# A change to a kernel

A Trainium2 kernel in raw Bass. Each change is traced through the code before it is run; then its result is given, and at the end why.

## The inputs

The reference program's inputs, by name, type and shape:

~~~text
x: float32 [3125, 48]
src: int32 [100000]
dst: int32 [100000]
edge_attr_40: float32 [100000, 40]
edge_type_8: int32 [100000]
edge_weight: float32 [100000]
edge_weight1: float32 [100000, 1]
node_type_119: int32 [3125]
node_vec: float32 [3125]
L0_gnn_Wq: float32 [4, 48, 48]
L0_gnn_gq: float32 [4, 48]
L0_gnn_bq: float32 [4, 48]
L0_gnn_Wk: float32 [4, 48, 48]
L0_gnn_gk: float32 [4, 48]
L0_gnn_bk: float32 [4, 48]
L0_gnn_Wm: float32 [4, 48, 48]
L0_gnn_Wu: float32 [4, 96, 48]
L0_gnn_go: float32 [4, 48]
L0_gnn_bo: float32 [4, 48]
L0_gnn_F1W: float32 [40, 48]
L0_gnn_F1b: float32 [48]
L0_gnn_F2W: float32 [48, 48]
L0_gnn_F2b: float32 [48]
L0_gnn_gn: float32 [48]
L0_gnn_bn: float32 [48]
L0_gnn_emb: float32 [119, 32]
L0_gnn_adapt: float32 [32, 32]
L3_gnn_weight1: float32 [8, 48, 48]
L3_gnn_weight2: float32 [8, 48, 48]
L3_gnn_bias1: float32 [48]
L3_gnn_bias2: float32 [48]
~~~

## The kernel

This version passes the check below. Parts that the changes do not touch are left out, as marked.

~~~python
import math
from contextlib import ExitStack
import numpy as np
import concourse.bass as bass
import concourse.mybir as mybir
F32 = mybir.dt.float32
BF16 = mybir.dt.bfloat16
F16 = mybir.dt.float16
I32 = mybir.dt.int32
ALU = mybir.AluOpType
ACT = mybir.ActivationFunctionType
X = mybir.AxisListType.X
P = 128
N = 3125
E = 100000
H = 48
# ... lines 17 to 20 left out
NB = -(-N // P)
TAIL = N - (NB - 1) * P
EP = 125
ET = E // EP
PAIRS = NB * NB
# ... lines 26 to 36 stand in the diff
SW = H + 1
SPB = 10
class Chain:
    def __init__(self, engine, sem, base=0):
        self.engine, self.sem, self.base, self.n = engine, sem, base, 0
    def note(self, instruction):
        self.n += 1
        instruction.then_inc(self.sem, 1)
    def step(self, instruction):
        self.note(instruction)
        self.engine.wait_ge(self.sem, self.base + self.n)
def sort_edges(nc, mem, io):
    KT = 20
    RT = 8
# ... lines 51 to 53 left out
    FR = 12
    with ExitStack() as ctx:
        def sb(name, shape, dt):
            return ctx.enter_context(nc.sbuf_tensor(name, shape, dt))
        def ps(name, shape, dt=F32):
            return ctx.enter_context(nc.psum_tensor(name, shape, dt))
        def sem(name):
            return ctx.enter_context(nc.semaphore(name))
        sblk = sb("sblk", [EP, ET], F32)
        dblk = sb("dblk", [EP, ET], F32)
        key = sb("key", [EP, ET], F16)
# ... lines 65 to 69 left out
        def sb(name, shape, dt):
            return inner.enter_context(nc.sbuf_tensor(name, shape, dt))
# ... lines 72 to 80 left out
        turn = sb("turn", [EP, ET], F32)
        fill = sb("fill", [P, FR, RW], F32)
# ... lines 83 to 91 left out
        before = sb("before", [NB, 1], F32)
        base = sb("base", [NB, NB], F32)
# ... lines 94 to 97 left out
        s_in = sem("s_in")
        s_fill = sem("s_fill")
        s_filled = sem("s_filled")
        s_const = sem("s_const")
        s_dve = sem("s_dve")
# ... lines 103 to 111 left out
        def inner_ps(name, shape, dt=F32):
# ... lines 113 to 116 left out
        TS = [(0, 512), (512, 512), (1024, T - 1024)]
        with nc.Block() as block:
            @block.sync
            def _(sp):
                for tile, name in ((src_i, "src"), (dst_i, "dst"), (typ_i, "edge_type_8")):
# ... lines 122 to 128 stand in the diff
                sp.wait_ge(s_filled, 16 * (T // FR))
            @block.gpsimd
            def _(pool):
                nc.gpsimd.memset(fill[:], 0.0).then_inc(s_fill, 1)
# ... lines 133 to 138 stand in the diff
                nc.gpsimd.iota(iota_t[:], [[1, T]], base=0, channel_multiplier=0,
                               allow_small_or_imprecise_dtypes=True).then_inc(s_const, 1)
                nc.gpsimd.memset(zero_n[:], 0.0).then_inc(s_const, 1)
            @block.scalar
            def _(act):
                act.wait_ge(s_turn, 1)
                nc.scalar.activation(sine, turn[:], ACT.Sin, scale=SIN_SCALE).then_inc(s_sine, 1)
# ... lines 146 to 152 left out
            def _(pe):
                def count(i, first=False):
# ... lines 155 to 166 left out
                nc.tensor.matmul(psc[0][:, 0:1], mem["upper"][0:NB, 0:NB], rows[:],
                                 start=True, stop=True).then_inc(s_before, 1)
# ... lines 169 to 260 left out
                    ch.step(v.tensor_copy(mem["sblk_t"][:, a:a + w], sb_ps[:, c, 0:w]))
        inner.close()
        def sb(name, shape, dt):
            return ctx.enter_context(nc.sbuf_tensor(name, shape, dt))
        rec = sb("rec", [EP, 2, RT, RW], F32)
# ... lines 266 to 293 left out
        with nc.Block() as block:
# ... lines 295 to 321 left out
            def _(act):
                with act.Fori(0, RSTEPS // 2) as i:
                    for b in range(2):
                        act.wait_ge(s_turned, 2 * i + b + 1)
                        nc.scalar.copy(ohbT[:, b, :, 0:EP], turned[b][:, :, 0:EP]).then_inc(s_evac, 1)
# ... lines 327 to 346 left out
            def _(dve):
                v = nc.vector
                dve.wait_ge(s_zero, 1)
                def places(i, first=False):
                    STEPS = 20
                    for b in range(2):
# ... lines 353 to 355 left out
                        iota = iota25[:].unsqueeze(1).to_broadcast([EP, RT, NB])
# ... lines 357 to 383 left out
                        dve.sem_inc(s_place, 1)
# ... lines 385 to 388 left out
def constants(nc, mem):
    with nc.sbuf_tensor("diff", [P, P], F32) as diff, nc.semaphore("s_diff") as s_diff, \
            nc.semaphore("s_made") as s_made, nc.Block() as block:
        @block.gpsimd
        def _(pool):
            nc.gpsimd.iota(diff[:], [[1, P]], base=0, channel_multiplier=-1,
                           allow_small_or_imprecise_dtypes=True).then_inc(s_diff, 1)
            for name in ("iota",):
                nc.gpsimd.iota(mem[name][:], [[1, P]], base=0, channel_multiplier=0,
                               allow_small_or_imprecise_dtypes=True).then_inc(s_diff, 1)
        @block.vector
        def _(dve):
            dve.wait_ge(s_diff, 2)
            for name in ("ident_bf", "ident_hf", "ident"):
# ... lines 403 to 411 stand in the diff
            return ctx.enter_context(nc.sbuf_tensor(name, shape, dt))
        is_last = sb("is_last", [1, T])
        spare = sb("spare", [1, T])
        real = sb("real", [1, T])
        entry = sb("entry", [1, T])
        dblk = sb("dblk_t", [1, T])
# ... lines 418 to 423 stand in the diff
        where = mem["where"]
        def by_group(row):
            return row[:].rearrange("o (g j) -> o g j", j=G)
        with nc.Block() as block:
            @block.gpsimd
            def _(pool):
                nc.gpsimd.iota(spare[:], [[0, T // SPARE], [1, SPARE]], base=PAIRS, channel_multiplier=0,
                               allow_small_or_imprecise_dtypes=True).then_inc(s_iota, 1)
            @block.vector
            def _(dve):
                v = nc.vector
                ch = Chain(dve, s_tab)
                ch.note(v.memset(where[:], 0))
                ch.note(v.memset(mem["keep"][:, 0:1], 0.0))
# ... lines 438 to 443 stand in the diff
                dve.wait_ge(s_iota, 1)
                ch.step(v.tensor_tensor(entry[:], pair, spare[:], ALU.subtract))
                ch.step(v.tensor_tensor(entry[:], entry[:], real[:], ALU.mult))
                ch.step(v.tensor_tensor(entry[:], entry[:], spare[:], ALU.add))
                ch.step(v.tensor_copy(mem["entry"][:], entry[:]))
                ch.step(v.scalar_tensor_tensor(dblk[:], mem["sblk_t"][0:1, :], -float(NB), pair, ALU.mult, ALU.add))
# ... lines 450 to 462 left out
def load_records(nc, mem, engine, rec, s_rec, s_free, i, first):
    for b in range(2):
        if not first:
            engine.wait_ge(s_free, 2 * i + b - 1)
        engine.dma_start(rec[:, b], mem["REC_G"][bass.ds(2 * i + b, 1)].rearrange("g p w -> p (g w)")
                         ).then_inc(s_rec[b], 16)
def adjacency(nc, mem):
    with ExitStack() as ctx:
        def sb(name, shape, dt=F32):
            return ctx.enter_context(nc.sbuf_tensor(name, shape, dt))
        def ps(name, shape, dt=F32):
            return ctx.enter_context(nc.psum_tensor(name, shape, dt))
        def sem(name):
            return ctx.enter_context(nc.semaphore(name))
        rec = sb("a_rec", [P, 2, G * RW])
# ... lines 478 to 482 left out
        sums = [ps(f"a_sums{b}", [P, G, 2 * P]) for b in range(2)]
# ... lines 484 to 494 left out
        with nc.Block() as block:
            @block.gpsimd
            def _(pool):
                load_records(nc, mem, pool, rec, s_rec, s_hot, 0, True)
                with pool.Fori(1, HALF) as i:
                    load_records(nc, mem, pool, rec, s_rec, s_hot, i, False)
# ... lines 501 to 553 left out
            def _(dve):
# ... lines 555 to 572 left out
                def add_up(i, b, first=False):
# ... lines 574 to 576 left out
                    for j in range(G):
                        t = i * (2 * G) + b * G + j
                        slot = b * G + j
# ... lines 580 to 591 left out
def scratch(nc):
    def dram(name, shape, dt=F32):
        return nc.dram_tensor(name, shape, dt, kind="Internal").ap()
    mem = {}
    mem["REC"] = dram("REC", [T * P, RW])
    mem["REC_G"] = mem["REC"].rearrange("(g p r) w -> g p (r w)", p=P, r=G)
    mem["OHT"] = dram("OHT", [NG, P, G * 2 * P], BF16)
    mem["H2"] = dram("H2", [NB * P, RELS * H])
# ... lines 600 to 606 stand in the diff
class Room:
    def __init__(self, nc, ctx, prefix):
        self.nc, self.ctx, self.prefix, self.sems = nc, ctx, prefix, []
        ctx.callback(self.clear)
    def sb(self, name, shape, dt=F32):
        return self.ctx.enter_context(self.nc.sbuf_tensor(self.prefix + name, shape, dt))
    def ps(self, name, shape, dt=F32):
        return self.ctx.enter_context(self.nc.psum_tensor(self.prefix + name, shape, dt))
    def sem(self, name):
        self.sems.append(self.nc.alloc_semaphore(self.prefix + name))
        return self.sems[-1]
# ... lines 618 to 640 stand in the diff
    return ap.unsqueeze(2).to_broadcast([P, NB, w])
def per_feature(ap):
    return ap.unsqueeze(1).to_broadcast([P, NB, H])
# ... lines 644 to 652 left out
        self.count = 0
def norm(nc, dve, ch, sc, out, x, g=None, b=None):
    wide = g is None
    down = 2.0 ** -32 if wide else 1.0
    most = float(np.finfo(np.float32).max) * down * down
# ... lines 658 to 667 left out
    v.tensor_scalar(sc.var[:], sc.var[:], 1.0 / H, 1e-5 * down * down, ALU.mult, ALU.add).then_inc(sc.s_var, 1)
# ... lines 669 to 677 left out
def norm_root(nc, act, sc, n):
    act.wait_ge(sc.s_var, n)
    nc.scalar.activation(sc.root[:], sc.var[:], ACT.Sqrt).then_inc(sc.s_root, 1)
def in_thirds(v, ch, table, row, at, width, x, rest):
    w = x.shape[-1]
    parts = [table[:].rearrange("p (c r) -> p c r", r=row)[:, :, k * width + at:k * width + at + w] for k in range(3)]
    ch.step(v.tensor_copy(parts[0], x))
    ch.step(v.tensor_tensor(rest, x, parts[0], ALU.subtract))
    ch.step(v.tensor_copy(parts[1], rest))
    ch.step(v.tensor_tensor(parts[2], rest, parts[1], ALU.subtract))
# ... lines 688 to 694 left out
def copy_turned(nc, act, xT, w, banks, s_turned, s_copied):
    for q in range(-(-NB // 4)):
        n = min(4, NB - 4 * q) * P
        act.wait_ge(s_turned, q + 1)
        nc.scalar.copy(xT[0:w, 4 * q * P:4 * q * P + n], banks[q % 2][0:w, 0:n]).then_inc(s_copied, 1)
QUADS = -(-NB // 4)
def start_nodes(nc, mem, io):
    for name, shape, dt in (("h", [P, NB, H], F32), ("x", [P, NB, H], F32), ("mult", [P, NB], F32),
# ... lines 703 to 710 stand in the diff
        z = room.sb("z", [P, NB], I32)
        ei = room.sb("ei", [P, NB, GD])
        eiT = room.sb("eiT", [GD, NB * P])
        gd = room.sb("gd", [P, NB, 81])
        rest = room.sb("rest", [P, NB, 81])
# ... lines 716 to 718 left out
        s_turned, s_copied, s_ej, s_dve, s_clip, s_log = (
            room.sem(n) for n in ("s_turned", "s_copied", "s_ej", "s_dve", "s_clip", "s_log"))
# ... lines 721 to 759 left out
            def _(act):
                act.wait_ge(s_clip, 1)
                nc.scalar.activation(mem["logm"][:], clipped[:], ACT.Ln).then_inc(s_log, 1)
                copy_turned(nc, act, eiT, GD, banks, s_turned, s_copied)
# ... lines 764 to 780 left out
                v.tensor_scalar(clipped[:], mem["mult"][:], 1.0, None, ALU.max).then_inc(s_clip, 1)
                dve.wait_ge(s_x, 32)
                ch.note(v.tensor_tensor(gd[:, :, 0:H], mem["x"][:], per_node(mem["mult"][:], H), ALU.mult))
                ch.note(v.tensor_copy(gd[:, :, 80], mem["mult"][:]))
# ... lines 785 to 793 left out
    most = {0: (NB - 1) * DW, G: (NB - 1) * SW3}.get(first, 3 * 512 - SW)
    _, values = nc.values_load_multi_w_load_instructions(
        mem["where"][0:1, bass.ds(n, 1), first:first + count].rearrange("o g k -> o (g k)"),
        engines=[nc.tensor.engine], min_val=0, max_val=most,
        skip_runtime_bounds_check_because="tile_tables works them out from blocks below NB")
    return values
def gather(nc, mem, out, hot, table, at, width, w):
    for k in range(3):
        last = nc.tensor.matmul(out, hot, mem[table][:, k * width:][:, bass.ds(at, w)], start=(k == 0), stop=(k == 2))
    return last
def zero_sums(nc, mem, sums, last_sem):
    for c in range(3):
        last = nc.tensor.matmul(sums[:, c, 0:SPB * SW], mem["nothing"][:], mem["zeros"][:], start=True, stop=False,
                                skip_group_check=True)
    return last
def add_sums(nc, sums, at, hot, msg):
    flat = sums[:].rearrange("p c w -> p (c w)")
    return nc.tensor.matmul(flat[:, bass.ds(at, SW)], hot, msg, start=False, stop=False, skip_group_check=True)
def read_sums(nc, v, ch, mem, sums):
    for c in range(3):
        n = min(SPB, NB - c * SPB)
        ch.step(v.tensor_copy(mem["sums"][:, c * SPB:c * SPB + n], sums[:, c, 0:n * SW].rearrange(
            "p (c w) -> p c w", w=SW)))
# ... lines 817 to 828 left out
        room = Room(nc, ctx, "g_")
        rec = room.sb("rec", [P, 2, G * RW])
        hot = room.sb("hot", [P, 2, G * 2 * P], BF16)
        eaT = room.sb("eaT", [RBF, 2, G * P])
        act_t = room.sb("act_t", [H + 1, 2, G * P])
        oh = room.sb("oh", [P, 2, G, P])
        msg = room.sb("msg", [P, 2, G, SW])
# ... lines 836 to 843 left out
        s_in = [room.sem(f"s_in{b}") for b in range(2)]
        s_eat, s_eac, s_z, s_silu, s_gate, s_got, s_msg, s_agg, s_dve, s_tick, s_one = (
            room.sem(n) for n in ("s_eat", "s_eac", "s_z", "s_silu", "s_gate", "s_got", "s_msg", "s_agg", "s_dve",
                                  "s_tick", "s_one"))
        eat = room.ps("eat", [RBF, G * P])
        zp = room.ps("zp", [H, G * P])
        got = [room.ps(f"got{b}", [P, G, 113]) for b in range(2)]
        gate = room.ps("gate", [P, G, H])
        sums = room.ps("sums", [P, 3, 512])
        def r3(b):
            return rec[:, b].rearrange("p (j w) -> p j w", w=RW)
# ... lines 855 to 858 left out
            def _(sp):
                sp.dma_start(f1w[:], io["L0_gnn_F1W"]).then_inc(s_w, 16)
                sp.dma_start(f1b[:], io["L0_gnn_F1b"].rearrange("(p o) -> p o", o=1)).then_inc(s_w, 16)
                sp.dma_start(f2w[0:H], io["L0_gnn_F2W"]).then_inc(s_w, 16)
                sp.dma_start(f2w[H:H + 1], io["L0_gnn_F2b"].rearrange("(o f) -> o f", o=1)).then_inc(s_w, 16)
                in_turns(sp, [(load_groups(nc, sp, mem, rec, hot, s_in, s_msg, s_got), 0)])
# ... lines 865 to 911 left out
                def add(n, b, first):
                    pe.wait_ge(s_msg, n + 1)
                    at = places(nc, pe, mem, n, G + 1, 1)
                    for j in range(G):
                        last = add_sums(nc, sums, at[0], oh[:, b, j], msg[:, b, j])
                    last.then_inc(s_agg, 1)
# ... lines 918 to 930 left out
                    ch.note(v.tensor_tensor(oh[:, b], mem["iota"][:].unsqueeze(1).to_broadcast([P, G, P]),
                                            r3(b)[:, :, SL:SL + 1].to_broadcast([P, G, P]), ALU.is_equal))
# ... lines 933 to 948 left out
def after_gate(nc, mem):
    with ExitStack() as ctx:
        room = Room(nc, ctx, "ag_")
        total = room.sb("total", [P, NB])
        s_dve = room.sem("s_dve")
        sc = NormScratch(room)
        with nc.Block() as block:
            @block.scalar
            def _(act):
                norm_root(nc, act, sc, 1)
# ... lines 959 to 962 left out
                ch.step(v.tensor_scalar(total[:], mem["sums"][:, :, H], 1e-8, None, ALU.max))
# ... lines 964 to 967 left out
def attention_tables(nc, mem, io, layer):
    with ExitStack() as ctx:
        room = Room(nc, ctx, f"t{layer}_")
        hT = room.sb("hT", [H, NB * P])
        w = room.sb("w", [H, 2 * H])
        rows = room.sb("rows", [P, 4, H])
# ... lines 974 to 979 stand in the diff
        qk = room.ps("qk", [P, 5, 512])
        with nc.Block() as block:
            @block.sync
            def _(sp):
                sp.dma_start(w[:, 0:H], io["L0_gnn_Wq"][layer]).then_inc(s_w, 16)
                sp.dma_start(w[:, H:2 * H], io["L0_gnn_Wk"][layer]).then_inc(s_w, 16)
                for k, name in enumerate(("gq", "bq", "gk", "bk")):
                    sp.dma_start(rows[:, k], io["L0_gnn_" + name][layer].partition_broadcast(P)).then_inc(s_w, 16)
            @block.scalar
            def _(act):
                copy_turned(nc, act, hT, H, banks, s_turned, s_copied)
                norm_root(nc, act, sc, 1)
                norm_root(nc, act, sc, 2)
# ... lines 993 to 1002 left out
            def _(dve):
# ... lines 1004 to 1006 left out
                ch.step(v.tensor_copy(kk[:, :, H], mem["logm"][:]))
                dve.wait_ge(s_qk, 1)
                dve.wait_ge(s_w, 96)
                for c in range(5):
# ... lines 1011 to 1194 stand in the diff
        hT = room.sb("hT", [H, NB * P])
        mT = room.sb("mT", [H, NB * P])
        aT = room.sb("aT", [H, NB * P])
# ... lines 1198 to 1202 left out
        s_w, s_dve, s_turned, s_copied, s_turned2, s_copied2, s_mean, s_m, s_mc, s_z = (
            room.sem(n) for n in ("s_w", "s_dve", "s_turned", "s_copied", "s_turned2", "s_copied2", "s_mean", "s_m",
                                  "s_mc", "s_z"))
        sc = NormScratch(room)
# ... lines 1207 to 1209 left out
        with nc.Block() as block:
            @block.sync
            def _(sp):
                sp.dma_start(wm[:], io["L0_gnn_Wm"][layer]).then_inc(s_w, 16)
                sp.dma_start(wu[:], io["L0_gnn_Wu"][layer].rearrange("(k p) n -> p k n", p=H)).then_inc(s_w, 16)
# ... lines 1215 to 1247 left out
                ch.step(v.tensor_scalar(den[:], mem["sums"][:, :, H], 1e-10, None, ALU.add))
                ch.step(v.reciprocal(den[:], den[:]))
                v.tensor_tensor(mean[:], mem["sums"][:, :, 0:H], per_node(den[:], H), ALU.mult).then_inc(s_mean, 1)
# ... lines 1251 to 1261 left out
        room = Room(nc, ctx, f"r{k}_")
        s_dve = room.sem("s_dve")
        sc = NormScratch(room)
        with nc.Block() as block:
            @block.scalar
            def _(act):
                norm_root(nc, act, sc, 1)
            @block.vector
            def _(dve):
                ch = Chain(dve, s_dve)
                ch.step(nc.vector.tensor_tensor(mem["x"][:], mem["x"][:], add, ALU.add))
                norm(nc, dve, ch, sc, out, mem["x"][:])
def propagate(nc, mem, half, steps, degrees):
    SLOTS = 5
# ... lines 1276 to 1278 left out
        room = Room(nc, ctx, f"p{half}_")
        block_row = room.sb("row", [P, SLOTS, NB * P])
        f = room.sb("f", [P, NB, H])
        first = room.sb("first", [P, NB, H])
        got = room.sb("got", [P, NB, H])
# ... lines 1284 to 1287 left out
        s_used, s_f, s_acc, s_dve, s_deg, s_root, s_start = (
            room.sem(n) for n in ("s_used", "s_f", "s_acc", "s_dve", "s_deg", "s_root", "s_start"))
# ... lines 1290 to 1307 left out
                        nc.tensor.matmul(acc[:, c, 0:SPB * SW], mem["nothing"][:], mem["zeros"][:], start=True,
                                         stop=False, skip_group_check=True)
# ... lines 1310 to 1321 left out
            def _(act):
                if degrees:
                    act.wait_ge(s_deg, 1)
                    nc.scalar.activation(root[:], deg[:], ACT.Sqrt).then_inc(s_root, 1)
# ... lines 1326 to 1376 left out
        room = Room(nc, ctx, "q_")
# ... lines 1378 to 1444 left out
        room = Room(nc, ctx, "l_")
        rec = room.sb("rec", [P, 2, G * RW])
        row = room.sb("row", [P, 2, G, H])
        oh = room.sb("oh", [P, 2, G, P])
        msg = room.sb("msg", [P, 2, G, SW])
        s_in = [room.sem(f"s_in{b}") for b in range(2)]
        s_got = [room.sem(f"s_got{b}") for b in range(2)]
        s_msg, s_agg, s_dve, s_zero, s_tick = (room.sem(n) for n in ("s_msg", "s_agg", "s_dve", "s_zero", "s_tick"))
        sums = room.ps("sums", [P, 3, 512])
        table = mem["H2"].rearrange("n (r w) -> (n r) w", w=H)
        def r3(b):
            return rec[:, b].rearrange("p (j w) -> p j w", w=RW)
# ... lines 1457 to 1460 left out
            def _(sp):
                in_turns(sp, [(load_groups(nc, sp, mem, rec, None, s_in, s_msg, None), 0)])
# ... lines 1463 to 1478 left out
                def add(n, b, first):
                    pe.wait_ge(s_msg, n + 1)
                    at = places(nc, pe, mem, n, 2 * G, G)
                    for j in range(G):
                        last = add_sums(nc, sums, at[j], oh[:, b, j], msg[:, b, j])
                    last.then_inc(s_agg, 1)
# ... lines 1485 to 1496 left out
                    ch.note(v.tensor_tensor(oh[:, b], mem["iota"][:].unsqueeze(1).to_broadcast([P, G, P]),
                                            r3(b)[:, :, DL:DL + 1].to_broadcast([P, G, P]), ALU.is_equal))
# ... lines 1499 to 1506 left out
def finish(nc, mem, io, out):
    with ExitStack() as ctx:
        room = Room(nc, ctx, "f_")
        b2 = room.sb("b2", [P, H])
        result = room.sb("result", [P, NB, H])
        s_w, s_dve, s_done, s_out = (room.sem(n) for n in ("s_w", "s_dve", "s_done", "s_out"))
        sc = NormScratch(room)
        body = (NB - 1) * P
        with nc.Block() as block:
            @block.sync
            def _(sp):
                sp.dma_start(b2[:], io["L3_gnn_bias2"].partition_broadcast(P)).then_inc(s_w, 16)
                sp.wait_ge(s_done, 1)
                sp.dma_start(out[0:body].rearrange("(c p) f -> p c f", p=P), result[:, 0:NB - 1]).then_inc(s_out, 16)
                sp.dma_start(out[body:N], result[0:TAIL, NB - 1]).then_inc(s_out, 16)
                sp.wait_ge(s_out, 32)
            @block.scalar
            def _(act):
                norm_root(nc, act, sc, 1)
            @block.vector
            def _(dve):
# ... lines 1528 to 1533 left out
                dve.sem_inc(s_done, 1)
def gnn_stack(nc, io, out):
    mem = scratch(nc)
# ... lines 1537 to 1540 left out
    start_nodes(nc, mem, io)
    gate_pass(nc, mem, io)
# ... lines 1543 to 1551 stand in the diff
    residual_norm(nc, mem, mem["x"][:], mem["h"][:], 1)
    propagate(nc, mem, 1, 10, 0)
# ... lines 1554 to 1574 left out
~~~

## The check

Each version is built for the chip and then run in the instruction-level simulator with its race detector on. The run must end, and the outputs must be finite and agree with the reference within bounds. A version can fail by a data race, a semaphore race, a deadlock, NaN or inf, wrong values, a read of memory that it has not written, or a refusal by the build. The simulator fills memory that was never written with NaN and refuses most reads of bytes that still belong to an earlier tile.

## Change 1, to the kernel above

~~~diff
--- before.py
+++ after.py
@@ -26,11 +26,12 @@
 G = 4
 T = -(-(E // P + PAIRS + (G - 1) * NB) // (2 * G)) * (2 * G)
 NG = T // G
+PAD = 49
 CW, W1, W2, W3, NORM, SL, DL, GIDX = 50, 51, 52, 53, 54, 55, 56, 57
 RW = 58
 META = RW - CW
-BIG = 1e30
-DW = 243
+BIG = 2.0 ** 100
+DW = 294
 SW3 = 147
 SPARE = 2 * G
 WHERE = 12
@@ -122,7 +123,7 @@
                     sp.dma_start(tile[:], io[name].rearrange("(p t) -> p t", p=EP)).then_inc(s_in, 16)
                 sp.dma_start(wt[:], io["edge_weight"].rearrange("(p t) -> p t", p=EP)).then_inc(s_in, 16)
                 sp.dma_start(nrm[:], io["edge_weight1"].rearrange("(p t) o -> p (t o)", p=EP)).then_inc(s_in, 16)
-                sp.wait_ge(s_fill, 3)
+                sp.wait_ge(s_fill, 4)
                 whole = mem["REC"].rearrange("(p k r) w -> p k r w", p=P, r=FR)
                 for k in range(T // FR):
                     sp.dma_start(whole[:, k], fill[:]).then_inc(s_filled, 16)
@@ -133,6 +134,7 @@
                 pool.wait_ge(s_fill, 1)
                 nc.gpsimd.memset(fill[:, :, SL:SL + 1], -1.0).then_inc(s_fill, 1)
                 nc.gpsimd.memset(fill[:, :, DL:DL + 1], -1.0).then_inc(s_fill, 1)
+                nc.gpsimd.memset(fill[:, :, PAD:PAD + 1], -BIG).then_inc(s_fill, 1)
                 nc.gpsimd.iota(iota25[:], [[1, NB]], base=0, channel_multiplier=0,
                                allow_small_or_imprecise_dtypes=True).then_inc(s_const, 1)
                 nc.gpsimd.memset(ones_n[:], 1.0).then_inc(s_const, 1)
@@ -403,9 +405,11 @@
                 nc.vector.tensor_scalar(mem[name][:], diff[:], 0.0, None, ALU.is_equal).then_inc(s_made, 1)
             nc.vector.tensor_scalar(mem["upper"][:], diff[:], 0.0, None, ALU.is_gt).then_inc(s_made, 1)
             nc.vector.tensor_scalar(mem["lower"][:], diff[:], 0.0, None, ALU.is_lt).then_inc(s_made, 1)
-            dve.wait_ge(s_made, 5)
+            nc.vector.tensor_scalar(mem["apart"][:], diff[:], 0.0, -BIG, ALU.not_equal, ALU.mult).then_inc(s_made, 1)
+            dve.wait_ge(s_made, 6)
 def tile_tables(nc, mem):
-    for name, shape, dt in (("keep", [P, T], F32), ("entry", [1, T], I32), ("where", [1, NG, WHERE], I32)):
+    for name, shape, dt in (("keep", [P, T], F32), ("entry", [1, T], I32), ("where", [1, NG, WHERE], I32),
+                            ("goes_on", [P, NG], F32), ("fresh", [P, NG], F32), ("last", [1, NB], I32)):
         mem[name] = nc.alloc_sbuf_tensor("m_" + name, shape, dt)
     with ExitStack() as ctx:
         def sb(name, shape, dt=F32):
@@ -418,6 +422,8 @@
         sblk = sb("sblk_c", [1, T])
         sums_at = sb("sums_at", [1, T])
         bank = sb("bank", [1, T])
+        upto = sb("upto", [1, NB, NG])
+        groups = sb("groups", [1, NB])
         s_iota = ctx.enter_context(nc.semaphore("s_iota"))
         s_tab = ctx.enter_context(nc.semaphore("s_tab"))
         pair = mem["pair"][0:1, :]
@@ -438,6 +444,14 @@
                 ch.note(v.tensor_tensor(mem["keep"][:, 1:T], mem["pair"][:, 1:T], mem["pair"][:, 0:T - 1],
                                         ALU.is_equal))
                 ch.note(v.memset(is_last[:], 0.0))
+                sblk_g = mem["sblk_t"][:].rearrange("p (g j) -> p g j", j=G)[:, :, 0]
+                ch.note(v.memset(mem["goes_on"][:, 0:1], 0.0))
+                ch.step(v.tensor_tensor(mem["goes_on"][:, 1:NG], sblk_g[:, 1:NG], sblk_g[:, 0:NG - 1], ALU.is_equal))
+                ch.note(v.tensor_scalar(mem["fresh"][:], mem["goes_on"][:], 0.0, -2 * BIG, ALU.is_equal, ALU.mult))
+                ch.step(v.tensor_tensor(upto[:], sblk_g[0:1].unsqueeze(1).to_broadcast([1, NB, NG]),
+                                        mem["iota"][0:1, 0:NB].unsqueeze(2).to_broadcast([1, NB, NG]), ALU.is_le))
+                ch.step(v.tensor_reduce(groups[:], upto[:], X, ALU.add))
+                ch.step(v.tensor_scalar(mem["last"][:], groups[:], 1.0, None, ALU.subtract))
                 ch.step(v.tensor_scalar(sblk[:], mem["sblk_t"][0:1, :], float(NB - 1), None, ALU.min))
                 ch.step(v.tensor_tensor(is_last[:, 0:T - 1], pair[:, 1:T], pair[:, 0:T - 1], ALU.not_equal))
                 ch.step(v.scalar_tensor_tensor(real[:], pair, float(PAIRS), is_last[:], ALU.is_lt, ALU.mult))
@@ -600,7 +614,7 @@
     mem["ADJ"] = dram("ADJ", [PAIRS + SPARE, P, 2 * P])
     for name, shape, dt in (("pair", [P, T], F32), ("sblk_t", [P, T], F32),
                             ("ident_bf", [P, P], BF16), ("ident_hf", [P, P], F16), ("ident", [P, P], F32),
-                            ("upper", [P, P], F32), ("lower", [P, P], F32),
+                            ("apart", [P, P], BF16), ("upper", [P, P], F32), ("lower", [P, P], F32),
                             ("iota", [P, P], F32)):
         mem[name] = nc.alloc_sbuf_tensor("m_" + name, shape, dt)
     return mem
@@ -618,23 +632,27 @@
     def clear(self):
         self.nc.clear_and_free_semaphores(self.sems)
         self.nc.all_engine_barrier()
-def in_turns(engine, stages):
+def in_turns(engine, stages, slots=2):
     most = max(lag for _, lag in stages)
     def turn(n, slot):
         for stage, lag in stages:
             if isinstance(n, int):
                 if 0 <= n - lag < NG:
-                    stage(n - lag, (n - lag) % 2, n - lag < 2)
+                    stage(n - lag, (n - lag) % slots, n - lag < slots)
             else:
-                stage(n - lag, (slot - lag) % 2, False)
-    start = (most + 3) // 2
-    for n in range(2 * start):
-        turn(n, n % 2)
-    with engine.Fori(start, NG // 2) as i:
-        for b in range(2):
-            turn(2 * i + b, b)
+                stage(n - lag, (slot - lag) % slots, False)
+    start = -(-(most + slots) // slots)
+    for n in range(slots * start):
+        turn(n, n % slots)
+    with engine.Fori(start, NG // slots) as i:
+        for b in range(slots):
+            turn(slots * i + b, b)
     for n in range(NG, NG + most):
-        turn(n, n % 2)
+        turn(n, n % slots)
+def loaded(n, slot, each, slots):
+    return each * (n // slots) + each if isinstance(n, int) else (each // slots) * (n - slot) + each
+def past(n, count):
+    return not isinstance(n, int) or n >= count
 def nodes(ap):
     return ap.rearrange("p c w -> p (c w)")
 def per_node(ap, w):
@@ -703,8 +721,7 @@
                             ("logm", [P, NB], F32), ("sums", [P, NB, SW], F32),
                             ("table_d", [P, NB * DW], BF16), ("table_s", [P, NB * SW3], BF16),
                             ("rows", [P, 2 + 2 * LAYERS, H], F32),
-                            ("nothing", [1, P], F32), ("zeros", [1, SPB * SW], F32),
-                            ("scores", [P, T], F32), ("tops", [P, T], F32)):
+                            ("nothing", [1, P], F32), ("zeros", [1, SPB * SW], F32)):
         mem[name] = nc.alloc_sbuf_tensor("m_" + name, shape, dt)
     with ExitStack() as ctx:
         room = Room(nc, ctx, "i_")
@@ -974,6 +991,7 @@
         q = room.sb("q", [P, NB, SW])
         kk = room.sb("kk", [P, NB, SW])
         rest = room.sb("rest", [P, NB, SW])
+        ones = room.sb("ones", [P, NB])
         s_w, s_dve, s_turned, s_copied, s_qk = (room.sem(n) for n in ("s_w", "s_dve", "s_turned", "s_copied", "s_qk"))
         sc = NormScratch(room)
         banks = [room.ps(f"bank{b}", [P, 512]) for b in range(2)]
@@ -1011,184 +1029,185 @@
                     block_qk = qk[:, c, 0:10 * H].rearrange("p (c w) -> p c w", w=2 * H)
                     ch.note(v.tensor_copy(q[:, 5 * c:5 * c + 5, 0:H], block_qk[:, :, 0:H]))
                     ch.step(v.tensor_copy(kk[:, 5 * c:5 * c + 5, 0:H], block_qk[:, :, H:2 * H]))
+                in_thirds(v, ch, mem["table_d"], DW, SW, 2 * SW, mem["h"][:], rest[:, :, 0:H])
+                ch.step(v.memset(ones[:], 1.0))
+                in_thirds(v, ch, mem["table_d"], DW, SW + H, 2 * SW, ones[:].unsqueeze(2), rest[:, :, 0:1])
                 norm(nc, dve, ch, sc, q[:, :, 0:H], q[:, :, 0:H], rows[:, 0], rows[:, 1])
                 norm(nc, dve, ch, sc, kk[:, :, 0:H], kk[:, :, 0:H], rows[:, 2], rows[:, 3])
-                in_thirds(v, ch, mem["table_d"], DW, 0, 81, kk[:], rest[:])
+                in_thirds(v, ch, mem["table_d"], DW, 0, 2 * SW, kk[:], rest[:])
                 in_thirds(v, ch, mem["table_s"], SW3, 0, SW, q[:], rest[:])
-def score_pass(nc, mem, layer):
+def attention_pass(nc, mem, layer):
+    SLOTS = 4
     with ExitStack() as ctx:
         room = Room(nc, ctx, f"s{layer}_")
-        rec = room.sb("rec", [P, 2, G * RW])
-        hot = room.sb("hot", [P, 2, G * 2 * P], BF16)
+        rec = room.sb("rec", [P, SLOTS, G * RW])
+        hot = room.sb("hot", [P, SLOTS, G, 2, P], BF16)
         key = room.sb("key", [P, G, SW])
         prod = room.sb("prod", [P, G, SW])
-        sc = room.sb("sc", [P, 2, G])
-        other = room.sb("other", [P, 2, G, P], BF16)
-        masked = room.sb("masked", [P, 2, G, P])
-        s_in = [room.sem(f"s_in{b}") for b in range(2)]
-        s_got, s_sc, s_masked, s_mt, s_mx, s_dve = (
-            room.sem(n) for n in ("s_got", "s_sc", "s_masked", "s_mt", "s_mx", "s_dve"))
-        got = [room.ps(f"got{b}", [P, 2, G, SW]) for b in range(2)]
-        mt = [room.ps(f"mt{b}", [P, G, P]) for b in range(2)]
+        raw = room.sb("raw", [P, G])
+        sc = room.sb("sc", [P, SLOTS, G])
+        oh = room.sb("oh", [P, SLOTS, G, P])
+        greatest = room.sb("greatest", [P, 1])
+        low = room.sb("low", [P, 1])
+        top3 = room.sb("top3", [P, 2, 3], BF16)
+        ref = room.sb("ref", [P, G])
+        diff = room.sb("diff", [P, 2, G])
+        es = room.sb("es", [P, 2, G])
+        msg = room.sb("msg", [P, 2, G, SW])
+        tops = room.sb("tops", [P, NG])
+        parts = room.sb("parts", [P, SW, NG])
+        best = room.sb("best", [P, NG])
+        scale = room.sb("scale", [P, 2, NG])
+        s_in = [room.sem(f"s_in{b}") for b in range(SLOTS)]
+        s_got, s_sc, s_mt, s_top, s_ref, s_diff, s_es, s_msg, s_agg, s_part, s_dve, s_scale, s_exp = (
+            room.sem(n) for n in ("s_got", "s_sc", "s_mt", "s_top", "s_ref", "s_diff", "s_es", "s_msg",
+                                  "s_agg", "s_part", "s_dve", "s_scale", "s_exp"))
+        s_steps = [room.sem(f"s_steps{k}") for k in range(3)]
+        gotd = [room.ps(f"gotd{b}", [P, G, 2 * SW]) for b in range(SLOTS)]
+        gotq = [room.ps(f"gotq{b}", [P, G, SW]) for b in range(2)]
+        mt = room.ps("mt", [P, G, P])
+        small = room.ps("small", [P, 512])
+        sums = small[:, 0:SW]
+        refs = small[:, SW:SW + 3 * G].rearrange("p (g k) -> p g k", k=3)
         def r3(b):
             return rec[:, b].rearrange("p (j w) -> p j w", w=RW)
         with nc.Block() as block:
             @block.sync
             def _(sp):
-                in_turns(sp, [(load_groups(nc, sp, mem, rec, hot, s_in, s_sc, s_got), 0)])
+                def load(n, b, first):
+                    if not first:
+                        sp.wait_ge(s_sc, n - 3)
+                    sp.dma_start(rec[:, b], mem["REC_G"][bass.ds(n, 1)].rearrange("g p w -> p (g w)")
+                                 ).then_inc(s_in[b], 16)
+                    if not first:
+                        sp.wait_ge(s_ref, n - 3)
+                    sp.dma_start(hot[:, b].rearrange("p g k c -> p (g k c)"),
+                                 mem["OHT"][bass.ds(n, 1)].rearrange("g p w -> p (g w)")).then_inc(s_in[b], 16)
+                in_turns(sp, [(load, 0)], SLOTS)
             @block.tensor
             def _(pe):
                 def gathers(n, b, first):
-                    pe.wait_ge(s_in[b], 32 + 32 * (n // 2) if isinstance(n, int) else 16 * (n - b) + 32)
+                    pe.wait_ge(s_in[b], loaded(n, b, 32, SLOTS))
                     if not first:
+                        pe.wait_ge(s_msg, n - 3)
+                    if past(n, 2):
                         pe.wait_ge(s_sc, n - 1)
                     at = places(nc, pe, mem, n, 0, G) + places(nc, pe, mem, n, G, 1)
                     for j in range(G):
-                        gather(nc, mem, got[b][:, 0, j], hot[:, b, 2 * j * P:(2 * j + 1) * P], "table_d", at[j], 81, SW)
-                        last = gather(nc, mem, got[b][:, 1, j], hot[:, b, (2 * j + 1) * P:(2 * j + 2) * P],
-                                      "table_s", at[G], SW, SW)
+                        gather(nc, mem, gotd[b][:, j], hot[:, b, j, 0], "table_d", at[j], 2 * SW, 2 * SW)
+                        last = gather(nc, mem, gotq[b % 2][:, j], hot[:, b, j, 1], "table_s", at[G], SW, SW)
                     last.then_inc(s_got, 1)
-                def turn_masked(n, b, first):
-                    pe.wait_ge(s_masked, n + 1)
-                    if not first:
-                        pe.wait_ge(s_mx, n - 1)
+                def turn_scores(n, b, first):
+                    pe.wait_ge(s_sc, n + 1)
+                    if past(n, 1):
+                        pe.wait_ge(s_top, n)
                     for j in range(G):
-                        last = nc.tensor.transpose(mt[b][:, j], masked[:, b, j], mem["ident"][:])
+                        nc.tensor.matmul(mt[:, j], mem["apart"][:], hot[:, b, j, 1], start=True, stop=False)
+                        last = nc.tensor.matmul(mt[:, j], sc[:, b, j:j + 1].to_broadcast([P, P]),
+                                                mem["ident"][:], start=False, stop=True)
                     last.then_inc(s_mt, 1)
-                in_turns(pe, [(gathers, 0), (turn_masked, 1)])
+                def gather_tops(n, b, first):
+                    pe.wait_ge(s_top, n + 1)
+                    if past(n, 1):
+                        pe.wait_ge(s_diff, n)
+                    if past(n, 2):
+                        pe.wait_ge(s_part, n - 1)
+                    for j in range(G):
+                        last = nc.tensor.matmul(refs[:, j], hot[:, b, j, 1], top3[:, b % 2],
+                                                start=True, stop=True)
+                    last.then_inc(s_ref, 1)
+                def add(n, b, first):
+                    pe.wait_ge(s_msg, n + 1)
+                    if past(n, 1):
+                        pe.wait_ge(s_part, n)
+                    pe.wait_ge(s_diff, min(n + 2, NG) if isinstance(n, int) else n + 2)
+                    for j in range(G):
+                        last = nc.tensor.matmul(sums, oh[:, b, j], msg[:, b % 2, j],
+                                                start=(j == 0), stop=(j == G - 1))
+                    last.then_inc(s_agg, 1)
+                in_turns(pe, [(gathers, 0), (gather_tops, 2), (turn_scores, 1), (add, 3)], SLOTS)
             @block.scalar
             def _(act):
-                def mask(n, b, first):
-                    act.wait_ge(s_sc, n + 1)
-                    if not first:
-                        act.wait_ge(s_mt, n - 1)
-                    for j in range(G):
-                        last = nc.scalar.activation(masked[:, b, j], other[:, b, j], ACT.Identity, scale=-BIG,
-                                                    bias=sc[:, b, j:j + 1])
-                    last.then_inc(s_masked, 1)
-                in_turns(act, [(mask, 0)])
+                def exponent(n, b, first):
+                    act.wait_ge(s_diff, n + 1)
+                    if past(n, 2):
+                        act.wait_ge(s_msg, n - 1)
+                    nc.scalar.activation(es[:, b % 2], diff[:, b % 2], ACT.Exp).then_inc(s_es, 1)
+                def keep_sums(n, b, first):
+                    act.wait_ge(s_agg, n + 1)
+                    nc.scalar.copy(parts[:, :, bass.ds(n, 1)].rearrange("p w o -> p (w o)"),
+                                   sums).then_inc(s_part, 1)
+                in_turns(act, [(exponent, 2), (keep_sums, 4)], SLOTS)
             @block.vector
             def _(dve):
                 v = nc.vector
                 def score(n, b, first):
-                    STEPS = 5
-                    ch = Chain(dve, s_dve, n * STEPS)
-                    dve.wait_ge(s_in[b], 32 + 32 * (n // 2) if isinstance(n, int) else 16 * (n - b) + 32)
+                    ch = Chain(dve, s_steps[0], n * 4)
+                    dve.wait_ge(s_in[b], loaded(n, b, 32, SLOTS))
                     if not first:
-                        dve.wait_ge(s_masked, n - 1)
-                    ch.note(v.tensor_tensor(other[:, b], mem["iota"][:].unsqueeze(1).to_broadcast([P, G, P]),
-                                            r3(b)[:, :, SL:SL + 1].to_broadcast([P, G, P]), ALU.not_equal))
+                        dve.wait_ge(s_agg, n - 3)
+                    ch.note(v.tensor_tensor(oh[:, b], mem["iota"][:].unsqueeze(1).to_broadcast([P, G, P]),
+                                            r3(b)[:, :, SL:SL + 1].to_broadcast([P, G, P]), ALU.is_equal))
                     dve.wait_ge(s_got, n + 1)
-                    ch.step(v.scalar_tensor_tensor(key[:], r3(b)[:, :, 0:SW], 0.1, got[b][:, 0], ALU.mult, ALU.add))
-                    ch.step(v.tensor_tensor(prod[:], key[:], got[b][:, 1], ALU.mult))
-                    ch.step(v.tensor_reduce(sc[:, b], prod[:], X, ALU.add))
-                    ch.step(v.tensor_copy(mem["scores"][:, bass.ds(n * G, G)], sc[:, b]))
-                    dve.sem_inc(s_sc, 1)
-                    assert ch.n == STEPS
-                def greatest(n, b, first):
+                    ch.step(v.scalar_tensor_tensor(key[:], r3(b)[:, :, 0:SW], 0.1, gotd[b][:, :, 0:SW],
+                                                   ALU.mult, ALU.add))
+                    ch.step(v.tensor_tensor(prod[:], key[:], gotq[b % 2][:], ALU.mult))
+                    ch.step(v.tensor_reduce(raw[:], prod[:], X, ALU.add))
+                    v.tensor_tensor(sc[:, b], raw[:], r3(b)[:, :, PAD], ALU.add).then_inc(s_sc, 1)
+                    assert ch.n == 4
+                def top(n, b, first):
+                    ch = Chain(dve, s_steps[1], n * 5)
                     dve.wait_ge(s_mt, n + 1)
-                    v.tensor_reduce(mem["tops"][:, bass.ds(n * G, G)], mt[b][:], X, ALU.max).then_inc(s_mx, 1)
-                in_turns(dve, [(score, 0), (greatest, 1)])
-                dve.wait_ge(s_mx, NG)
-def softmax_tables(nc, mem, layer):
-    with ExitStack() as ctx:
-        room = Room(nc, ctx, f"m{layer}_")
-        other = room.sb("other", [P, 2, T])
-        junk = room.sb("junk", [P, T])
-        top = room.sb("top", [P, NB])
-        rest = room.sb("rest", [P, NB, H])
-        ones = room.sb("ones", [P, NB])
-        s_dve = room.sem("s_dve")
+                    ch.step(v.tensor_reduce(greatest[:], mt[:].rearrange("p j e -> p (j e)"), X, ALU.max))
+                    ch.note(v.tensor_copy(tops[:, bass.ds(n, 1)], greatest[:]))
+                    ch.step(v.tensor_copy(top3[:, b % 2, 0:1], greatest[:]))
+                    ch.step(v.tensor_tensor(low[:], greatest[:], top3[:, b % 2, 0:1], ALU.subtract))
+                    ch.step(v.tensor_copy(top3[:, b % 2, 1:2], low[:]))
+                    v.tensor_tensor(top3[:, b % 2, 2:3], low[:], top3[:, b % 2, 1:2], ALU.subtract
+                                    ).then_inc(s_top, 1)
+                    assert ch.n == 5
+                def differences(n, b, first):
+                    ch = Chain(dve, s_steps[2], n * 2)
+                    dve.wait_ge(s_ref, n + 1)
+                    ch.step(v.tensor_reduce(ref[:], refs, X, ALU.add))
+                    ch.step(v.tensor_tensor(diff[:, b % 2], sc[:, b], ref[:], ALU.subtract))
+                    v.tensor_scalar(diff[:, b % 2], diff[:, b % 2], 20.0, None, ALU.min).then_inc(s_diff, 1)
+                    assert ch.n == 2
+                def messages(n, b, first):
+                    dve.wait_ge(s_es, n + 1)
+                    if past(n, 2):
+                        dve.wait_ge(s_agg, n - 1)
+                    v.tensor_tensor(msg[:, b % 2], gotd[b][:, :, SW:2 * SW],
+                                    es[:, b % 2].unsqueeze(2).to_broadcast([P, G, SW]), ALU.mult).then_inc(s_msg, 1)
+                in_turns(dve, [(messages, 3), (score, 0), (differences, 2), (top, 1)], SLOTS)
         with nc.Block() as block:
+            @block.scalar
+            def _(act):
+                act.wait_ge(s_scale, 1)
+                nc.scalar.activation(scale[:], scale[:], ACT.Exp).then_inc(s_exp, 1)
             @block.vector
             def _(dve):
                 v = nc.vector
                 ch = Chain(dve, s_dve)
-                for c in range(NB):
-                    ch.step(v.tensor_scalar(other[:, c % 2], mem["sblk_t"][:], float(c), -BIG, ALU.not_equal, ALU.mult))
-                    ch.step(v.tensor_tensor_reduce(junk[:], mem["tops"][:], other[:, c % 2], 1.0, -BIG,
-                                                   ALU.add, ALU.max, top[:, c:c + 1]))
-                ch.step(v.tensor_scalar(top[:], top[:], -BIG, None, ALU.max))
-                in_thirds(v, ch, mem["table_s"], SW3, 0, SW, top[:].unsqueeze(2), rest[:, :, 0:1])
-                in_thirds(v, ch, mem["table_d"], DW, 0, 81, mem["h"][:], rest[:])
-                ch.step(v.memset(ones[:], 1.0))
-                in_thirds(v, ch, mem["table_d"], DW, H, 81, ones[:].unsqueeze(2), rest[:, :, 0:1])
-def weight_pass(nc, mem, layer):
-    with ExitStack() as ctx:
-        room = Room(nc, ctx, f"w{layer}_")
-        rec = room.sb("rec", [P, 2, G * RW])
-        hot = room.sb("hot", [P, 2, G * 2 * P], BF16)
-        oh = room.sb("oh", [P, 2, G, P])
-        diff = room.sb("diff", [P, 2, G])
-        es = room.sb("es", [P, 2, G])
-        msg = room.sb("msg", [P, 2, G, SW])
-        s_in = [room.sem(f"s_in{b}") for b in range(2)]
-        s_got, s_diff, s_es, s_msg, s_agg, s_dve = (
-            room.sem(n) for n in ("s_got", "s_diff", "s_es", "s_msg", "s_agg", "s_dve"))
-        got = [room.ps(f"got{b}", [P, G, SW + 1]) for b in range(2)]
-        sums = room.ps("sums", [P, 3, 512])
-        def r3(b):
-            return rec[:, b].rearrange("p (j w) -> p j w", w=RW)
-        with nc.Block() as block:
-            @block.sync
-            def _(sp):
-                in_turns(sp, [(load_groups(nc, sp, mem, rec, hot, s_in, s_diff, s_got), 0)])
-            @block.tensor
-            def _(pe):
-                def gathers(n, b, first):
-                    pe.wait_ge(s_in[b], 32 + 32 * (n // 2) if isinstance(n, int) else 16 * (n - b) + 32)
-                    if not first:
-                        pe.wait_ge(s_msg, n - 1)
-                    at = places(nc, pe, mem, n, 0, G) + places(nc, pe, mem, n, G, 1)
-                    for j in range(G):
-                        gather(nc, mem, got[b][:, j, 0:SW], hot[:, b, 2 * j * P:(2 * j + 1) * P], "table_d",
-                               at[j], 81, SW)
-                        last = gather(nc, mem, got[b][:, j, SW:SW + 1], hot[:, b, (2 * j + 1) * P:(2 * j + 2) * P],
-                                      "table_s", at[G], SW, 1)
-                    last.then_inc(s_got, 1)
-                def add(n, b, first):
-                    pe.wait_ge(s_msg, n + 1)
-                    at = places(nc, pe, mem, n, G + 1, 1)
-                    for j in range(G):
-                        last = add_sums(nc, sums, at[0], oh[:, b, j], msg[:, b, j])
-                    last.then_inc(s_agg, 1)
-                zero_sums(nc, mem, sums, None)
-                in_turns(pe, [(gathers, 0), (add, 2)])
-            @block.scalar
-            def _(act):
-                def exponent(n, b, first):
-                    act.wait_ge(s_diff, n + 1)
-                    if not first:
-                        act.wait_ge(s_msg, n - 1)
-                    nc.scalar.activation(es[:, b], diff[:, b], ACT.Exp).then_inc(s_es, 1)
-                in_turns(act, [(exponent, 0)])
-            @block.vector
-            def _(dve):
-                v = nc.vector
-                def differences(n, b, first):
-                    STEPS = 3
-                    ch = Chain(dve, s_dve, n * STEPS)
-                    dve.wait_ge(s_in[b], 32 + 32 * (n // 2) if isinstance(n, int) else 16 * (n - b) + 32)
-                    if not first:
-                        dve.wait_ge(s_agg, n - 1)
-                    ch.note(v.tensor_tensor(oh[:, b], mem["iota"][:].unsqueeze(1).to_broadcast([P, G, P]),
-                                            r3(b)[:, :, SL:SL + 1].to_broadcast([P, G, P]), ALU.is_equal))
-                    dve.wait_ge(s_got, n + 1)
-                    if not first:
-                        dve.wait_ge(s_es, n - 1)
-                    ch.step(v.tensor_tensor(diff[:, b], mem["scores"][:, bass.ds(n * G, G)], got[b][:, :, SW],
-                                            ALU.subtract))
-                    ch.step(v.tensor_scalar(diff[:, b], diff[:, b], 20.0, None, ALU.min))
-                    dve.sem_inc(s_diff, 1)
-                    assert ch.n == STEPS
-                def messages(n, b, first):
-                    dve.wait_ge(s_es, n + 1)
-                    v.tensor_tensor(msg[:, b], got[b][:, :, 0:SW], es[:, b].unsqueeze(2).to_broadcast([P, G, SW]),
-                                    ALU.mult).then_inc(s_msg, 1)
-                in_turns(dve, [(differences, 0), (messages, 1)])
-                dve.wait_ge(s_agg, NG)
-                ch = Chain(dve, s_dve, NG * 3)
-                read_sums(nc, v, ch, mem, sums)
+                ch.step(v.tensor_tensor_scan(best[:], mem["fresh"][:], tops[:], 0.0, ALU.add, ALU.max))
+                ch.note(v.memset(scale[:, 0, 0:1], 0.0))
+                ch.note(v.tensor_tensor(scale[:, 0, 1:NG], best[:, 0:NG - 1], best[:, 1:NG], ALU.subtract))
+                ch.step(v.tensor_tensor(scale[:, 1], tops[:], best[:], ALU.subtract))
+                v.tensor_scalar(scale[:], scale[:], 20.0, None, ALU.min).then_inc(s_scale, 1)
+                dve.wait_ge(s_exp, 1)
+                ch.step(v.tensor_tensor(scale[:, 0], scale[:, 0], mem["goes_on"][:], ALU.mult))
+                ch.step(v.tensor_tensor(parts[:], parts[:], scale[:, 1].unsqueeze(1).to_broadcast([P, SW, NG]),
+                                        ALU.mult))
+                add_groups(nc, dve, ch, mem, parts, scale[:, 0])
+def add_groups(nc, dve, ch, mem, parts, carry):
+    v = nc.vector
+    for w in range(SW):
+        ch.note(v.tensor_tensor_scan(parts[:, w], carry, parts[:, w], 0.0, ALU.mult, ALU.add))
+    dve.wait_ge(ch.sem, ch.base + ch.n)
+    for c in range(NB):
+        at = nc.vector.value_load(mem["last"][0:1, c:c + 1], min_val=0, max_val=NG - 1)
+        ch.note(v.tensor_copy(mem["sums"][:, c], parts[:, :, bass.ds(at, 1)].rearrange("p w o -> p (w o)")))
+    dve.wait_ge(ch.sem, ch.base + ch.n)
 def update(nc, mem, io, layer):
     with ExitStack() as ctx:
         room = Room(nc, ctx, f"u{layer}_")
@@ -1543,9 +1562,7 @@
     after_gate(nc, mem)
     for layer in range(LAYERS):
         attention_tables(nc, mem, io, layer)
-        score_pass(nc, mem, layer)
-        softmax_tables(nc, mem, layer)
-        weight_pass(nc, mem, layer)
+        attention_pass(nc, mem, layer)
         update(nc, mem, io, layer)
     residual_norm(nc, mem, mem["x"][:], mem["h"][:], 0)
     propagate(nc, mem, 0, 5, 1)
~~~

### Trace

1. The hunks in order.
- Constants: PAD=49, BIG=2^100, DW 243→294.
- `sort_edges`: one more Pool memset, of column 49 of `fill`; SP waits for 4 on `s_fill`.
- `constants`: new bf16 `apart`; `s_made` reaches 6.
- `tile_tables`: `goes_on`, `fresh`, `last`, with temporaries `upto` and `groups`.
- `in_turns` takes `slots`; new helpers `loaded` and `past`.
- `start_nodes`: `scores` and `tops` leave `mem`.
- `attention_tables`: `table_d` now holds kk, then h and ones.
- `score_pass`, `softmax_tables` and `weight_pass` become `attention_pass`: 4 slots, PSUM `gotd` ×4, `gotq` ×2, `mt`, `small`, and 13 named semaphores plus `s_in` and `s_steps`; `add_groups` follows.
- `gnn_stack` calls the new pass.

2. Sizes. T = ceil((781+625+75)/8)·8 = 1488, so NG = 372, which is 93 turns of 4 slots. T//FR = 124, exact.

3. `fill`: is the new memset ordered? Pool waits `s_fill` ≥ 1 after the full memset, and columns 49, 56 and 55 are disjoint. The increments total 4, matching `sp.wait_ge(s_fill, 4)`. Closed.

4. `constants`: three identities, `upper`, `lower` and `apart` make 6 increments, so `dve.wait_ge(s_made, 6)` is exact. `apart` is allocated in `scratch` as BF16, and -2^100 is exact there.

5. `tile_tables`: do the new reads follow their writes? `goes_on[:, 0:1]` is noted, then the tensor_tensor is stepped, so the wait covers both before `fresh` reads them. `upto` and `groups` are each stepped before the next reader, and `last` is stepped as well. `iota` and `sblk_t` come from earlier blocks. Closed.

6. `in_turns` with slots=2: `-(-(most + 2) // 2)` equals `(most + 3) // 2`, so other passes keep their turns. With slots=4, most=3 or 4 gives start=2, so 8 turns are unrolled; in the loop n−lag ≥ 4, hence `first` False and `past` True are right. `loaded` gives 32·(n//4)+32, and in registers 8·(n−slot)+32, the same number.

7. `attention_tables`: row width 3·98 = 294 = DW. kk goes to columns 0..48 of each third, h to 49..96, ones to 97. The `gather` of width 98 reads exactly those. h is read before the norms change q and kk, and `rest` is stepped between uses. Closed.

8. Space in the new pass. PSUM: `gotd` is 1568 bytes per slot, `gotq` 784, `mt` 2048, `small` 2048, so 4+2+1+1 = 8 banks, exactly all of them. SBUF: `parts` is 49·372·4 = 72,912 bytes, `hot` 8192, `oh` 8192, the rest about 13 KB, so near 102 KB. The printed persistent tensors are near 89 KB. About 191 KB against the roughly 208 KiB the Trainium skill states as usable on trn2 leaves a margin above 5 KiB.

9. The engine orders in turn t, from the stage lists:
- PE: gathers(t), gather_tops(t−2), turn_scores(t−1), add(t−3).
- ACT: exponent(t−2), keep_sums(t−4).
- DVE: messages(t−3), score(t), differences(t−2), top(t−1).

10. Turns 0 to 2. Gathers 0..2 need `s_in[b]` = 32; gathers(2) has `past(2, 2)` and waits `s_sc` ≥ 1, given by score(0) in DVE turn 0. PE turn 1: turn_scores(0) waits `s_sc` ≥ 1; DVE top(0) follows and `s_top` = 1. PE turn 2: gather_tops(0) waits `s_top` ≥ 1 only, so `s_ref` = 1; then turn_scores(1). DVE turn 2: score(2), differences(0) gives `s_diff` = 1, top(1) gives `s_top` = 2. ACT turn 2: exponent(0) gives `s_es` = 1.

11. Turn 3. PE: gathers(3) waits `s_sc` ≥ 2; gather_tops(1) waits `s_top` ≥ 2 and `s_diff` ≥ 1, so `s_ref` = 2; turn_scores(2) waits `s_sc` ≥ 3 and `s_top` ≥ 2; add(0) waits `s_msg` ≥ 1 and `s_diff` ≥ 2. DVE: messages(0), score(3), differences(1) giving `s_diff` = 2, top(2) giving `s_top` = 3. ACT: exponent(1). Then add(0) runs and `s_agg` = 1. The bank `small` holds both `sums` and `refs`, and add(0)'s `s_diff` ≥ 2 keeps it off the reads of `refs`. No stall so far.

12. Turn 4 on PE. gathers(4) waits `s_msg` ≥ 1 and `s_sc` ≥ 3, both met. SP's load(4) needs `s_sc` ≥ 1 and `s_ref` ≥ 1, met. Then gather_tops(2) waits `s_top` ≥ 3 (met), `s_diff` ≥ 2 (met), and by `if past(n, 2): pe.wait_ge(s_part, n - 1)` it waits `s_part` ≥ 1. Who gives that?

13. `s_part` is incremented only by keep_sums, and its first trip, keep_sums(0), stands in ACT turn 4. The list is `[(exponent, 2), (keep_sums, 4)]`, so exponent(2) comes before it on the same stream. exponent(2) begins `act.wait_ge(s_diff, n + 1)`, which is `s_diff` ≥ 3.

14. Does anything else raise `s_diff` to 3? Only differences(2), in DVE turn 4, which opens with `dve.wait_ge(s_ref, n + 1)`, `s_ref` ≥ 3. The third increment of `s_ref` is `last.then_inc(s_ref, 1)` at the end of gather_tops(2), the instruction group that is waiting.

15. The ring is complete: gather_tops(2) on PE waits for keep_sums(0) on ACT; that stands behind exponent(2); that waits for differences(2) on DVE; that waits for gather_tops(2). Could keep_sums(0) overtake exponent(2)? The waits are on ACT's own instruction stream, and the Trainium skill describes ScalarE's queue as strict FIFO. Its operands are ready, since `s_agg` = 1, but it is never reached. The ring depends on no timing.

16. Remaining places, briefly. `top3` slot 0 is rewritten by top(2) after differences(1) saw `s_ref` ≥ 2, so gather_tops(0) is finished with it. `mt` is rewritten only after `s_top` ≥ n. `scale` is complete before the Exp: column 0 by the memset, the rest by the two subtracts, though the clip follows a step that covers all of them. The record padding column in `sort_edges`' `rec` is written in omitted lines.

17. Weighing. No race or illegal operand shows in the printed code before turn 4 of layer 0. The cycle of steps 12 to 15 is met on every schedule. The forecast is that the run stops in `attention_pass` with PE, ACT and DVE waiting on `s_part`, `s_diff` and `s_ref`: a deadlock. The residual doubt lies in omitted lines and builder checks that could refuse the kernel first.

Verdict before the run: it deadlocks (chance of passing: 3 in 100).

### Result

The version deadlocked.

~~~text
DeadlockException: Deadlock detected!
simulate(): machine quiescent with 22 timeline(s) still parked — deadlock:
  core 0 I-19121: parked on SemWait { wait: SyncWait { sync_type: semaphore, id: 152, ant_name: Some("s0_s_ref"), wait_mode: sem_ge_reg, wait_value: None, wait_reg: Some("SP_tmp_3672") }, receive_overhead_ns: 0 }
  core 0 I-4344: parked on SemWait { wait: SyncWait { sync_type: semaphore, id: 157, ant_name: Some("s0_s_part"), wait_mode: sem_ge_imm, wait_value: Some(1), wait_reg: None }, receive_overhead_ns: 29 }
  core 0 I-5491: parked on SemWait { wait: SyncWait { sync_type: semaphore, id: 153, ant_name: Some("s0_s_diff"), wait_mode: sem_ge_imm, wait_value: Some(3), wait_reg: None }, receive_overhead_ns: 4 }
  core 0 I-5684: parked on SemWait { wait: SyncWait { sync_type: semaphore, id: 152, ant_name: Some("s0_s_ref"), wait_mode: sem_ge_imm, wait_value: Some(3), wait_reg: None }, receive_overhead_ns: 7 }
[cut]
~~~

## Trying a fix

Steps 12 to 15 found this. The printed waits are PE's `s0_s_part` for 1, ACT's `s0_s_diff` for 3 and DVE's `s0_s_ref` for 3; the register wait on `s0_s_ref` is SP's. The rest is cut. ACT must run `keep_sums` first in each turn.

~~~diff
--- before.py
+++ after.py
@@ -1138,5 +1138,5 @@
                     nc.scalar.copy(parts[:, :, bass.ds(n, 1)].rearrange("p w o -> p (w o)"),
                                    sums).then_inc(s_part, 1)
-                in_turns(act, [(exponent, 2), (keep_sums, 4)], SLOTS)
+                in_turns(act, [(keep_sums, 4), (exponent, 2)], SLOTS)
             @block.vector
             def _(dve):
~~~

In turn t, `keep_sums(t - 4)` needs only `add(t - 4)` from PE turn t-1, and every wait before that add is met by turn t-1. So `gather_tops(t - 2)` gets its `s_part`, and then `differences` and `exponent` follow. No count or space changes, and the waits protecting `small` remain. The risk is a fault hidden behind the stall: the untried scans, the register reads of `last`, or same-engine reuse of `raw`. Chance of passing: 82 in 100.

The patched version passed the check.

The run confirms that the listed order ends the stall and that the scans, the reads of `last` and the reuse of `raw` pass the check; the patched version was not run on a chip. The patch cures the fault and gives up no overlap: `exponent(n)` already depended on `keep_sums(n - 2)`, through `differences(n)` and the `s_part` wait of `gather_tops(n)`. No other printed stage list needs mending.

## Why change 1 failed

The deciding rule comes from the code: an engine takes its stages and waits in stream order, so a stage that frees a buffer must not stand behind one that needs the blocked engine's next result. Before the change, the ACT streams of `score_pass` and `weight_pass` held one stage each, and `sums` was read only after the loop. A chip would hang too (not run): the ring depends on no timing, and the Trainium skill names an unsatisfiable set of semaphore waits as a cause of hangs.

The trace in hindsight. The forecast was right, with the right cause; steps 12 to 15 decided it. Step 8 took each PSUM tensor to fill whole banks and summed only printed SBUF tensors; that the run reached the simulator settles that the build accepted the space and operands, which was part of the doubt left in step 17. Step 16's remark on the padding column of `rec` in `sort_edges` rests on left-out lines; the patched version shows no failure there in the simulator.

To carry over. When stages with different lags share one engine's stream, run the first turns by hand for each wait on a buffer that another stage frees, and check that the trip that frees it does not stand in its stream behind a trip that needs a result which the waiting engine makes only after that wait.
